# A change to a kernel

A Trainium2 kernel in raw Bass. Each change is traced through the code before it is run; then its result is given, and at the end why.

## The inputs

From the reference program:

~~~python
kernel_name = 'mk_macaron_d2_jaxref_r8_4f1001'
~~~

The reference program's inputs, by name, type and shape:

~~~text
L0_attn_hidden_states: float32 [4, 1024, 256]
L0_attn_Wq: float32 [2048, 256]
L0_attn_bq: float32 [2048]
L0_attn_Wk: float32 [512, 256]
L0_attn_bk: float32 [512]
L0_attn_Wv: float32 [512, 256]
L0_attn_bv: float32 [512]
L0_attn_Wo: float32 [256, 2048]
L0_ffn_weight: float32 [256, 256]
L0_ffn_bias: float32 [256]
L1_attn_w_qkv: float32 [256, 6144]
L1_attn_w_out: float32 [2048, 256]
L1_ffn_Wr: float32 [256, 1]
L1_ffn_br: float32 [1]
L1_ffn_W1: float32 [256, 1024]
L1_ffn_b1: float32 [1024]
L1_ffn_W2: float32 [1024, 256]
L1_ffn_b2: float32 [256]
~~~

## The kernel

This version passes the check below. Parts that the changes do not touch are left out, as marked.

~~~python
import concourse.bass as bass
from concourse import mybir
from contextlib import ExitStack
F32 = mybir.dt.float32
F32R = mybir.dt.float32r
BF16 = mybir.dt.bfloat16
ALU = mybir.AluOpType
ACT = mybir.ActivationFunctionType
AX = mybir.AxisListType
P = 128
B, S, D = 4, 1024, 256
KT = D // P
TB = S // P
NT = B * TB
H, HD = 16, 128
# ... lines 16 to 40 left out
        self.x = sb("x_resident", [P, NT, D], F32)
# ... lines 42 to 94 left out
TURN_JOBS = {5: ("X", 0), 6: ("X", 1), 7: ("X", 2), 8: ("X", 3)}
STEPS = {"QA": (QUANT_JOBS, 18), "QB": (QUANT_JOBS, 18), "FA": (ROUTED_JOBS, 55), "FB": (ROUTED_JOBS, 55), "X": (TURN_JOBS, 10)}
QUANT, ROUTED = ("QA", "QB"), ("FA", "FB")
ACT_TAKES = ("QT", "R", "T", "M1", "HX")
HIGHS = ("K", "Q", "V", "X", "G", "N", "TURN", "MADE")
# ... lines 100 to 102 left out
class Plan:
    def __init__(self, begin, end, rows, chain, tail, banks, own):
# ... lines 105 to 124 left out
        for kinds in (QUANT, ROUTED, ("X",)):
            for i, kb in enumerate([(k, b) for _, k, b in order if k in kinds]):
                self.no[kb] = i if kinds != ("X",) else kb[1]
        self.place, self.claim, self.high, self.by_dve, self.by_act, self.taker = {}, {}, {}, {}, {}, []
        for t in range(self.begin, self.end):
# ... lines 130 to 134 left out
            if self.job(t):
                self.count(*self.job(t))
# ... lines 137 to 140 left out
    def job(self, t):
        if t not in self.at:
            return None
        kind, b, s = self.at[t]
        if s not in STEPS[kind][0]:
            return None
        name, part = STEPS[kind][0][s]
        return name, self.no[kind, b], part
# ... lines 149 to 179 left out
        self.before = sb("before", [P, P], BF16)
# ... lines 181 to 307 left out
def act_evict(nc, act, c, t):
    if not c.plan.job(t - 1):
        return
    kind, v, part = c.plan.job(t - 1)
# ... lines 312 to 318 left out
    elif kind == "X":
# ... lines 320 to 370 left out
def dve_evict(nc, dve, sh, c, t):
    if not c.plan.job(t - 1):
        return
    kind, v, part = c.plan.job(t - 1)
# ... lines 375 to 378 left out
    if kind in ("X", "G"):
# ... lines 380 to 389 left out
    elif kind == "X":
# ... lines 391 to 393 left out
    elif kind == "G":
        nc.vector.tensor_reduce(c.zsum[:, 0:1], src[:, D:D + TB], AX.X, ALU.add).then_inc(c.f_zs, 1)
# ... lines 396 to 414 left out
def dve_statistics(nc, dve, sh, c, kind, b, s):
    no = c.plan.ln_no[kind, b]
    if s == 0:
        if kind == "FA":
            dve.wait_ge(c.q_add, 4 * c.plan.no["QB", b] + 4)
        elif kind == "X":
            dve.wait_ge(c.taken, c.plan.by_dve["SC", c.plan.no["FA", b], 3])
# ... lines 422 to 441 left out
def dve_background(nc, dve, sh, c, t):
# ... lines 443 to 450 left out
    if kind == "X" and 4 <= s < 8:
        part = s - 4
        if part >= 2:
            dve.wait_ge(c.made, c.plan.made("X", n, part - 2))
        for j in range(2):
            layernorm_tile(nc, sh, c.xs[:, part % 2, j * D:(j + 1) * D], c.x(b, 2 * part + j), 2 * part + j).then_inc(c.xs_set, 1)
    if kind in QUANT:
        if 5 <= s < 9:
            lo = 2 * (s - 5)
            dve.wait_ge(c.q_xn, TB * n + lo + 2)
            nc.vector.tensor_reduce(c.amax[:, lo:lo + 2], c.tiles[:, lo:lo + 2, :], AX.X, ALU.max,
# ... lines 462 to 472 left out
    if kind in ROUTED:
# ... lines 474 to 484 left out
        if s == 13:
            dve.wait_ge(c.took, c.plan.by_act["R", n, 1])
            nc.vector.tensor_reduce(c.peak[:], c.row, AX.X, ALU.max, negate=True).then_inc(c.f_nm, 1)
# ... lines 488 to 512 left out
def pe_background(nc, pe, sh, c, t):
    if not c.plan.job(t):
        return
    kind, v, part = c.plan.job(t)
    out = claim(pe, c, kind, v, part)
    if kind == "QT":
        pe.wait_ge(c.q_qb, 2 * v + part + 1)
        turned = out[:].bitcast(BF16).rearrange("p (t k d) -> p t k d", t=4, k=KT)
        for j in range(4):
            for k in range(KT):
                last = nc.tensor.transpose(turned[:, j, k, :], c.qb[:, 4 * part + j, k * P:(k + 1) * P], sh.identb[:])
# ... lines 524 to 529 left out
    elif kind == "X":
# ... lines 531 to 599 left out
def first_layer_phase(nc, sh, c, kv, a):
    with ExitStack() as ctx:
# ... lines 602 to 673 left out
        def _(dve):
# ... lines 675 to 682 left out
            link(nc.vector.tensor_reduce(wmax[:], w[:], AX.X, ALU.max, apply_absolute_value=True))
# ... lines 684 to 698 left out
            for h in range(2):
# ... lines 700 to 703 left out
                nc.vector.tensor_reduce(amax[:, at], xn[:, at, :], AX.X, ALU.max, apply_absolute_value=True).then_inc(s_amax, 1)
# ... lines 705 to 732 left out
        def _(act):
            act.wait_ge(s_kv, 16)
            nc.scalar.activation(wh, w_raw, ACT.Copy).then_inc(s_kvh, 1)
            for j in range(TB + 1):
                if j < TB:
                    if j % 4 == 0:
                        act.wait_ge(s_rec, j // 4 + 1)
                    nc.scalar.activation(qm[:, j, :], xn[:, j, :], ACT.Copy, scale=rec[:, j:j + 1], bias=MAGIC).then_inc(s_qm, 1)
                if j >= 1:
                    act.wait_ge(s_qm, j)
                    nc.scalar.activation(qb[:, j - 1, :], qm[:, j - 1, :], ACT.Copy, bias=-MAGIC).then_inc(s_qb, 1)
        @block.tensor
        def _(pe):
            pe.wait_ge(s_v, 7)
            for t in range(KT):
                for k in range(KT):
                    last = nc.tensor.transpose(ps_w[:, k * D + t * P:k * D + (t + 1) * P],
                                               wq[:, t, k * P:(k + 1) * P], sh.identb[:])
            last.then_inc(s_wt, 1)
            for t in range(KT):
                last = nc.tensor.transpose(ps_s[:, t * P:(t + 1) * P],
                                           wscale[:, t:t + 1].to_broadcast([P, P]), sh.ident[:])
            last.then_inc(s_wt, 1)
            idle_products(nc, sh, ps_y[-1][:].rearrange("p a d -> p (a d)"), wq[:].rearrange("p a d -> p (a d)"), 34)
            pe.wait_ge(s_v, 10)
            for h in range(2):
                pe.wait_ge(s_qb, 4 * h + 4)
                for j in range(4):
                    for k in range(KT):
                        last = nc.tensor.transpose(ps_t[h][:, j, k, :], qb[:, 4 * h + j, k * P:(k + 1) * P], sh.identb[:])
                last.then_inc(s_t, 1)
            for j in range(TB):
                if j % 4 == 0:
                    pe.wait_ge(s_qT, j // 4 + 1)
                for k in range(KT):
                    last = nc.tensor.matmul(ps_y[j // 2][:, j % 2, :], qT[:, j, k, :], sh.wqT[:, k, :],
                                            start=(k == 0), stop=(k == KT - 1))
                if j % 2:
                    last.then_inc(s_acc, 1)
LAG = 2
LOOP = 2 * H
MW = D + 2
KW = 2 * CH // 4
PK = 2 * HD
CHUNK = HD + 2
KROW = 4 * CHUNK
KVR = 6
BANKS = 7
NORM_FIRST = [-16, 11] + [LOOP * (b - 1) + 1 for b in range(2, B)]
NORM_AT = {first + 2 * part: (b, part) for b, first in enumerate(NORM_FIRST) for part in range(4)}
def kv_steps(v):
    b, p = divmod(v, 2)
    if p == 0 and b < 2:
        return [(LOOP - H - 1 if b else 1 - H) + i for i in range(TB)]
    return [LOOP * b + H * p - 23 + 2 * i for i in range(TB)]
def sums_lag(v):
    return 5 if v else 4
def linear_rows():
    rows, sums = {}, {}
    for v in range(2 * B):
        steps = kv_steps(v)
        for i, t in enumerate(steps):
            rows.setdefault(t, []).append(("KV", v, i))
            sums[t + sums_lag(v)] = v, i
        done = steps[-1] + sums_lag(v)
        rows.setdefault(done + 2, []).append(("TURN", v, 0))
        for i in range(4):
            rows.setdefault(done + 4 + 2 * i, []).append(("MADE", 2 * v + i // 2, i % 2))
    for t, (b, part) in NORM_AT.items():
        rows.setdefault(t, []).append(("N", b, part))
    return rows, sums
def step_claims(t):
    if 0 <= t < LOOP * B:
        yield ("QUERY", t), "phi", t + 1
    m = t - LAG
    if 0 <= m < LOOP * B:
        for j in range(3):
            yield ("OUT", m, j), "x", 3 * m + j + 1
        yield ("OUT", m, 3), "y3", m + 1
def linear_attention_phase(nc, sh, c, kv, a):
# ... lines 813 to 819 stand in the diff
        for kind, v, part in rows.get(t, []):
            if kind == "KV":
                kv_time[t] = len(kv_time), v, part
    made_time = {}
    for t in range(BEGIN, END + LAG):
        for kind, v, part in rows.get(t, []):
            if kind == "MADE":
                made_time[t] = 2 * v + part
    with ExitStack() as ctx:
        def sb(name, shape, dt):
            return ctx.enter_context(nc.sbuf_tensor(f"li_{name}", shape, dt))
        def pair(name, shape):
            return sb(f"{name}_hi", shape, F32R), sb(f"{name}_lo", shape, F32R)
        def sem(name):
            return sh.sem(f"li_{name}")
        xh, xl = c.xh, c.xl
        xs = sb("xn", [P, 2, PAIR], F32)
        wh, wl, bkv = kv.hi, kv.lo, kv.bias
        z = sb("z", [P, 3, 2 * PK], F32)
        ekk = sb("ekk", [P, 2, PK], F32)
        f = sb("f", [P, 2, CH], F32)
        ph, pl = pair("phi", [P, LAG + 1, CH])
        nil = sb("nil", [P, P], F32R)
        kvh, kvl = pair("kv", [P, KVR, KROW])
        kvs = sb("kvs", [P, 2, HD], F32)
        kvTh, kvTl = pair("kvT", [P, 2, HD])
        mh, ml = pair("m", [P, H, MW])
        wo_raw = sb("wo_raw", [P, CH], F32)
        woh, wol = pair("wo", [P, CH])
        wq_raw = sb("wq_raw", [P, 2, KT * HD], F32)
        wqh, wql = pair("wq", [P, 2, KT * HD])
        wq_kept = nc.dram_tensor("li_wq_kept", (H, 2, P, KT * HD), F32).ap()
        wo_kept = nc.dram_tensor("li_wo_kept", (2 * KVH, 2, P, CH), F32).ap()
        bias_in = sb("bias_in", [P, H], F32)
        bias = sb("bias", [P, 2, H], F32)
        norm = sb("norm", [P, TC], F32)
        rnorm = sb("rnorm", [P, 2, TC], F32)
        ybuf = sb("ybuf", [P, 2, D], F32)
        raw = sb("raw", [P, 2, D], F32)
        ps = ctx.enter_context(nc.psum_tensor("li_ps", [P, 8, CH], F32))
        c.begin(sh, "lc", plan, [ps[:, i, :] for i in range(BANKS)], lambda b: TB * b)
        c.first_x = 0
        ln = Ln(sh, "li")
        s_ones = sem("ones")
        s_xs, s_ek, s_phik, s_kvh, s_kl, s_kvs = (sem(n) for n in ("xs", "ek", "phik", "kvh", "kl", "kvs"))
        s_tile, s_den, s_sum_out = (sem(n) for n in ("tile", "den", "sum_out"))
        s_wo, s_woh, s_wol = (sem(n) for n in ("wo", "woh", "wol"))
        s_wq = [sem("wq0"), sem("wq1")]
        s_wqh, s_wql, s_bias_in, s_bias = (sem(n) for n in ("wqh", "wql", "bias_in", "bias"))
        s_wq_kept, s_wq_back = ([sem(f"{n}{i}") for i in range(2)] for n in ("wq_kept", "wq_back"))
        s_wo_kept, s_wo_back = sem("wo_kept"), sem("wo_back")
        s_q, s_uq, s_eq, s_f, s_ph, s_pl, s_y, s_norm, s_rn, s_x, s_y3, s_x3 = (sem(n) for n in (
            "q", "uq", "eq", "f", "ph", "pl", "y", "norm", "rn", "x", "y3", "x3"))
        s_raw = [sem("raw0"), sem("raw1")]
        s_split = sem("split")
        s_early, s_early_hi, s_early_lo = sem("early"), sem("early_hi"), sem("early_lo")
        aw = AttentionWeights(kv)
        c.own_emptied = {"phi": s_f, "x": s_x, "y3": s_y3}
        block = ctx.enter_context(nc.Block())
        def out_banks(m):
            at = plan.claim["OUT", m, 0] % BANKS
            n = min(TC, BANKS - at)
            yield slice(0, n), slice(at, at + n)
            if n < TC:
                yield slice(n, TC), slice(0, TC - n)
        def q_step(t):
            return 0 <= t < END
        def y_step(t):
            return LAG <= t < END + LAG
        def x_tile_of(m, j):
            return sh.x[:, m // LOOP * TB + m % 2 * TC + j, :]
        def ready(dve, kind, b):
            if kind == "QA":
                dve.wait_ge(sh.x_in[b], 16)
            if kind == "QB":
                dve.wait_ge(s_x, 3 * LOOP)
                dve.wait_ge(s_x3, LOOP)
        c.ready = ready
        chunks = lambda kvx, k: kvx[:, k % KVR, :].rearrange("p (c w) -> p c w", c=4)
        acc = ps[:, BANKS, :]
# ... lines 900 to 966 left out
        def _(pool):
# ... lines 968 to 984 left out
            for t in range(BEGIN, plan.end):
                if q_step(t - 1):
                    k = t - 1
                    pool.wait_ge(s_ph, k + 1)
                    nc.gpsimd.tensor_tensor(pl[:, k % (LAG + 1), :], f[:, k % 2, :], ph[:, k % (LAG + 1), :].bitcast(F32),
                                            ALU.subtract).then_inc(s_pl, 1)
                if y_step(t - 1):
                    m = t - 1 - LAG
# ... lines 993 to 1027 left out
        def _(act):
# ... lines 1029 to 1048 left out
            for t in range(BEGIN, plan.end):
                if q_step(t - 1):
                    act.wait_ge(s_f, t)
                    nc.scalar.activation(ph[:, (t - 1) % (LAG + 1), :], f[:, (t - 1) % 2, :], ACT.Copy).then_inc(s_ph, 1)
# ... lines 1053 to 1085 left out
                if y_step(t):
                    m = t - LAG
# ... lines 1088 to 1100 left out
        def _(dve):
# ... lines 1102 to 1124 left out
            def normalise(t):
                for b, first in enumerate(NORM_FIRST):
                    s = t - first + 5
                    if b and 0 <= s < 3:
                        if s == 0:
                            dve.wait_ge(c.q_add, 4 * plan.no["QA", b] + 4)
# ... lines 1131 to 1147 left out
            for t in range(BEGIN, plan.end):
# ... lines 1149 to 1165 left out
                if y_step(t):
                    m = t - LAG
# ... lines 1168 to 1179 left out
                if y_step(t):
                    m = t - LAG
# ... lines 1182 to 1186 left out
        def _(pe):
            def job(kind, v, part):
                out = claim(pe, c, kind, v, part)
                if kind == "N":
                    pe.wait_ge(s_xs, TB * v + 2 * part + 2)
                    for j in range(2):
                        for k in range(KT):
                            last = nc.tensor.transpose(out[:, k * 2 * P + j * P:k * 2 * P + (j + 1) * P],
                                                       xs[:, part % 2, j * D + k * P:j * D + (k + 1) * P], sh.ident[:])
                elif kind == "KV":
                    b, p = divmod(v, 2)
                    if p == 0 and part % 2 == 0:
                        pe.wait_ge(c.taken, by_dve["N", b, part // 2])
                    ts, ws = slice(part * P, (part + 1) * P), slice(p * 2 * PK, (p + 1) * 2 * PK)
                    for k in range(KT):
                        last = split3(nc, out[:], xh[:, b % 2, k, ts], xl[:, b % 2, k, ts], wh[:, k, ws], wl[:, k, ws],
                                      start=(k == 0), stop=(k == KT - 1))
                elif kind == "TURN":
                    pe.wait_ge(s_kvs, 2 * v + 2)
                    for j in range(2):
                        last = nc.tensor.transpose(out[:, j * HD:(j + 1) * HD], kvs[:, j, :], sh.ident[:])
                else:
                    pe.wait_ge(c.taken, by_dve["TURN", v // 2, 0])
                    i = 2 * v + part
                    if i < 2 * KVH:
                        pe.wait_ge(s_wol, i + 1)
                    else:
                        pe.wait_ge(s_wo_back, 32 * (i - 2 * KVH + 1))
                    last = split3(nc, out[:], kvTh[:, v % 2, :], kvTl[:, v % 2, :], woh[:], wol[:], start=True, stop=True)
                last.then_inc(c.made, 1)
# ... lines 1217 to 1230 left out
            for t in range(BEGIN, plan.end):
                if q_step(t):
# ... lines 1233 to 1238 left out
                    for k in range(KT):
                        ws = slice(k * HD, (k + 1) * HD)
                        last = split3(nc, c.own_bank(("QUERY", t)), wqh[:, t // 2 % 2, ws], wql[:, t // 2 % 2, ws],
                                      xh[:, t // LOOP % 2, k, ts], xl[:, t // LOOP % 2, k, ts], start=(k == 0), stop=(k == KT - 1))
                    last.then_inc(s_q, 1)
                if y_step(t):
                    m = t - LAG
                    head = m // 2 % H
                    pe.wait_ge(s_pl, m + 1)
                    if m % 4 == 0:
                        pe.wait_ge(c.taken, by_dve["MADE", m // LOOP * KVH + head // GQ, head // 2 % 2])
                    for j in range(TC):
                        wait_emptied(pe, c, plan.claim["OUT", m, j])
                        ts = slice(j * P, (j + 1) * P)
                        last = split3(nc, c.own_bank(("OUT", m, j))[:, 0:MW], ph[:, m % (LAG + 1), ts], pl[:, m % (LAG + 1), ts],
# ... lines 1254 to 1257 left out
                for kind, v, part in rows.get(t, []):
                    job(kind, v, part)
# ... lines 1260 to 1297 left out
def turned_tile(t):
    u, slot = divmod(t, TB)
    back, i = (u - 1, slot + TB - 2) if slot < 2 else (u, slot - 2)
    return (back, i) if 0 <= back < UNITS else None
# ... lines 1302 to 1306 left out
def attention_phase(nc, sh, c, kv, a, out):
    heads = {u: head_jobs(u) for u in range(-1, UNITS + 1)}
    plan = Plan(0, SLOTS + TB, lambda t: attention_rows(heads, t),
                [("QB", 1, 4), ("FA", 1, 0), ("X", 1, 0), ("QB", 2, 0), ("FA", 2, 0), ("X", 2, 0), ("FB", 0, TB * H + TB),
                 ("QB", 3, 0), ("FA", 3, 0), ("X", 3, 0), ("FB", 1, 2 * TB * H + TB), ("FB", 2, 3 * TB * H + TB)], [], 3, turns_at)
    made, high, by_dve, by_act = plan.made, plan.high, plan.by_dve, plan.by_act
    w_in = a["attn_w"]
    with ExitStack() as ctx:
# ... lines 1315 to 1335 left out
        s_spill, s_back = sem("spill"), sem("back")
# ... lines 1337 to 1350 left out
        (f_tA, f_hotT, f_got, f_fh, f_fl, f_z, f_zs, f_zi, f_wt, f_hid, f_hide, f_hx, f_g, f_gh, f_gl, f_m2, f_o, f_oh, f_ol, f_sc,
         f_out) = (sem(f"last_{n}") for n in (
            "turned", "hotT", "got", "fh", "fl", "z", "zs", "zi", "wt", "hid", "hid_out", "hx", "g", "gh", "gl", "m2", "o", "oh",
# ... lines 1354 to 1371 left out
        def ready(dve, kind, b):
            if kind == "QB" and b == 3:
# ... lines 1374 to 1446 left out
                    nc.gpsimd.sem_inc(s_split, 1)
                    return
                if part in (LAST_W1, LAST_W2):
                    hi, lo = last_weight(part, v)
                    if v >= 4:
                        pool.wait_ge(s_score, TB * UNITS)
                    elif part == LAST_W1:
                        pool.wait_ge(s_score, TB * (UNITS - 1))
                    else:
                        pool.wait_ge(s_o, 2 * (UNITS - 2))
                    k = last_order[part, v] + 1
                    if len(hi.shape) == 3:
                        src, none = src.rearrange("p (k d) -> p k d", k=KT), nil3
                    nc.gpsimd.tensor_tensor(hi, src, none, ALU.add).then_inc(f_whi, 1)
                    pool.wait_ge(f_whi, k)
                    nc.gpsimd.tensor_tensor(lo, src, hi.bitcast(F32), ALU.subtract).then_inc(f_w, 1)
                    pool.wait_ge(f_w, k)
                    nc.gpsimd.sem_inc(s_split, 1)
                    return
                if part == WV:
                    hi, lo = aw.parts(part, v)
                    src, none = src.rearrange("p (k d) -> p k d", k=KT), nil3
                    if v >= 2:
                        pool.wait_ge(c.made, made("V", v // 2 - 1, 3))
                else:
                    hi, lo = aw.parts(part, v)
                    if v >= 1:
                        kind, last = {WK: ("K", 1), WQ: ("Q", 1), WO: ("Y", 3)}[part]
                        pool.wait_ge(c.made, made(kind, v - 1, last))
                nc.gpsimd.tensor_tensor(hi, src, none, ALU.add).then_inc(s_wh[part], 1)
                pool.wait_ge(s_wh[part], splits(part, v))
                nc.gpsimd.tensor_tensor(lo, src, hi.bitcast(F32), ALU.subtract).then_inc(s_w[part], 1)
                pool.wait_ge(s_w[part], splits(part, v))
                nc.gpsimd.sem_inc(s_split, 1)
            for t in range(plan.begin, plan.end):
                for part, v in pieces(t):
                    split(part, v)
                    n += 1
                pool_background(nc, pool, sh, c, t)
                if t == SLOTS + 3:
                    ln_rstd(nc, pool, sh, ln, 0, 4, 0)
            ln_rstd(nc, pool, sh, ln, 1, 4, 4)
            pool.wait_ge(f_l, 2)
            for j in range(TB):
                pool.wait_ge(f_half, j + 1)
                x = c.x(LB, j)
                nc.gpsimd.tensor_tensor(x, x, half_tile(j), ALU.add).then_inc(f_x, 1)
        @block.scalar
        def _(act):
            def probT_high(u, i, half):
                act.wait_ge(s_pT, 2 * TB * u + 2 * i + half + 1)
                nc.scalar.activation(ph[:, i // TC, 4 * half:4 * half + 4, (i % TC) * P:(i % TC + 1) * P],
                                     c.turned_bank(2 * TB * u + 2 * i + half), ACT.Copy).then_inc(s_ph, 1)
            def job_high(u, slot, late=False):
                for at, kind, v, part, behind in heads[u]:
                    if kind == "Y" or behind != late or slot not in (None, at + late):
                        continue
                    act.wait_ge(c.made, made(kind, v, part))
                    src = c.bank(kind, v, part)[:]
                    if kind == "K":
                        nc.scalar.activation(kh[:, v % 2, part * CH:(part + 1) * CH], src, ACT.Copy).then_inc(c.high, 1)
                    elif kind == "Q":
                        nc.scalar.activation(qh[:, part * CH:(part + 1) * CH], src, ACT.Copy, scale=SC).then_inc(c.high, 1)
                    else:
                        nc.scalar.activation(head_pair(vh, v, part), src.rearrange("p (t a d) -> p t a d", t=2, a=2),
                                             ACT.Copy).then_inc(c.high, 1)
            def out_high(u, half):
                act.wait_ge(s_o, 2 * u + half + 1)
                nc.scalar.activation(oh, ps_o[:], ACT.Copy).then_inc(s_oh, 1)
            for t in range(plan.begin, plan.end):
                if t == 0:
                    job_high(-1, None)
                if t >= SLOTS + TB:
                    continue
                u, slot = divmod(t, TB)
                has_last, has_own = u >= 1, u < UNITS
                turned = turned_tile(t)
                if turned:
                    back, i = turned
                    probT_high(back, i, 0)
# ... lines 1527 to 1540 stand in the diff
            def hot_turned(h):
                act.wait_ge(f_tA, h + 1)
                nc.scalar.activation(c.hotT[:, 4 * h:4 * h + 4, :].rearrange("p t d -> p (t d)"), ps_job[1 + h][:],
                                     ACT.Copy).then_inc(f_hotT, 1)
            for j in range(TB):
                act.wait_ge(f_xn, j + 1)
                if j >= 4:
                    act.wait_ge(f_x, j - 3)
                nc.scalar.activation(half_tile(j), c.tiles[:, j, :], ACT.Copy, scale=0.5).then_inc(f_half, 1)
            hot_turned(0)
            act.wait_ge(f_got, 1)
            nc.scalar.activation(c.fh, got, ACT.Copy).then_inc(f_fh, 1)
            hot_turned(1)
            act.wait_ge(f_peak, 1)
            nc.scalar.activation(c.ex[:], c.logit[:], ACT.Exp, bias=c.peak[:, 0:1]).then_inc(f_e, 1)
            act.wait_ge(f_x, TB)
            nc.scalar.activation(gelu[:, 0, 0:1], c.one, ACT.Gelu).then_inc(f_g, 1)
            for h in range(2):
                act.wait_ge(f_hid, h + 1)
                nc.scalar.activation(c.hid[:, h * CH:(h + 1) * CH], ps_s[0][:, h * CH:(h + 1) * CH], ACT.Copy).then_inc(f_hide, 1)
            act.wait_ge(f_g, 1)
            for h in range(2):
                act.wait_ge(f_hx, h + 1)
                for j in range(4):
                    nc.scalar.activation(gelu[:, 4 * h + j, :], ps_job[1 + h][:, j * P:(j + 1) * P], ACT.Gelu,
                                         bias=c.b1[:, 4 * h + j:4 * h + j + 1]).then_inc(f_g, 1)
                act.wait_ge(f_g, 4 * h + 5)
                nc.scalar.activation(c.gh[:, 4 * h:4 * h + 4, :], gelu[:, 4 * h:4 * h + 4, :], ACT.Copy).then_inc(f_gh, 1)
            act.wait_ge(f_o, 1)
            nc.scalar.activation(c.ofh, c.o[:], ACT.Copy).then_inc(f_oh, 1)
        @block.vector
        def _(dve):
            def probT_low(u, i, half):
                dve.wait_ge(s_ph, 2 * TB * u + 2 * i + half + 1)
                at = (slice(None), i // TC, slice(4 * half, 4 * half + 4), slice((i % TC) * P, (i % TC + 1) * P))
                nc.vector.tensor_tensor(pl[at], c.turned_bank(2 * TB * u + 2 * i + half), ph[at].bitcast(F32),
                                        ALU.subtract).then_inc(s_pl, 1)
            def job_low(u, slot, late=False):
                for at, kind, v, part, behind in heads[u]:
                    if behind != late or slot not in (None, at + late):
                        continue
                    src = c.bank(kind, v, part)[:]
                    if kind == "Y":
                        dve.wait_ge(c.made, made(kind, v, part))
                        for j in range(2):
                            tile = 2 * part + j
                            x = c.x(v // H, tile)
                            last = nc.vector.scalar_tensor_tensor(x, src[:, j * D:(j + 1) * D], rinv[:, v % 2, tile:tile + 1],
                                                                  x, ALU.mult, ALU.add)
                        last.then_inc(c.taken, 1)
                        continue
                    dve.wait_ge(c.high, high[kind, v, part])
                    if kind == "K":
                        at_ = (slice(None), v % 2, slice(part * CH, (part + 1) * CH))
                        nc.vector.tensor_tensor(kl[at_], src, kh[at_].bitcast(F32), ALU.subtract).then_inc(c.taken, 1)
                    elif kind == "Q":
                        at_ = (slice(None), slice(part * CH, (part + 1) * CH))
                        nc.vector.scalar_tensor_tensor(ql[at_], src, SC, qh[at_].bitcast(F32), ALU.mult,
                                                       ALU.subtract).then_inc(c.taken, 1)
                    else:
                        nc.vector.tensor_tensor(head_pair(vl, v, part), src.rearrange("p (t a d) -> p t a d", t=2, a=2),
                                                head_pair(vh, v, part).bitcast(F32), ALU.subtract).then_inc(c.taken, 1)
            def out_low(u, half):
                dve.wait_ge(s_oh, 2 * u + half + 1)
                nc.vector.tensor_tensor(ol, ps_o[:], oh.bitcast(F32), ALU.subtract).then_inc(s_ol, 1)
            def inverse(u, half):
                dve.wait_ge(s_exp, TB * u + TC * half + TC)
                at = (slice(None), u % 2, slice(TC * half, TC * half + TC))
                nc.vector.reciprocal(rinv[at], rsum[at]).then_inc(s_rinv, 1)
            def last_statistics(h):
                dve.wait_ge(c.taken, by_dve["Y", UNITS - 1, 2 * h + 1])
                for j in range(4 * h, 4 * h + 4):
                    nc.vector.bn_stats(sh.stats[:, j, :], c.x(LB, j)).then_inc(ln.stats, 1)
                dve.wait_ge(ln.stats, 4 * h + 4)
                aggregate(nc, dve, sh, ln.mv, h, 4, 4 * h)
            def last_logits(h):
                dve.wait_ge(ln.rstd, h + 1)
                for j in range(4 * h, 4 * h + 4):
                    layernorm_tile(nc, sh, c.tiles[:, j, :], c.x(LB, j), j).then_inc(f_xn, 1)
                for j in range(4 * h, 4 * h + 4):
# ... lines 1621 to 1638 left out
            def last_layer():
# ... lines 1640 to 1655 left out
                nc.vector.tensor_reduce(c.peak[:], row[:], AX.X, ALU.max, negate=True).then_inc(f_peak, 1)
# ... lines 1657 to 1663 left out
                nc.vector.tensor_reduce(c.zsum[:, 0:1], ps_job[0][:, 0:TB], AX.X, ALU.add).then_inc(f_zs, 1)
# ... lines 1665 to 1683 left out
            for t in range(plan.begin, plan.end):
# ... lines 1685 to 1690 left out
                turned = turned_tile(t)
                if turned:
                    back, i = turned
                    probT_low(back, i, 0)
                job_low(u, slot, late=True)
                dve_evict(nc, dve, sh, c, t)
                if has_own:
                    dve.wait_ge(s_score, TB * u + slot + 1)
                    nc.vector.tensor_reduce(nmax[:, slot:slot + 1], ps_s[slot % 2][:], AX.X, ALU.max,
                                            negate=True).then_inc(s_max, 1)
                if turned:
                    probT_low(back, i, 1)
# ... lines 1703 to 1718 left out
        def _(pe):
            def job(u, slot):
                for at, kind, v, part, _ in heads[u]:
                    if slot not in (None, at):
                        continue
                    out = claim(pe, c, kind, v, part)[:]
                    if kind in ("K", "Q"):
                        wpart, xpar = {"K": WK, "Q": WQ}[kind], v // H % 2
                        if part == 0:
                            wait_split(pe, wpart, v)
                        if kind == "K" and part == 0 and v % H == 0 and v:
                            pe.wait_ge(c.taken, by_dve["X", v // H, 3])
                        for k in range(KT):
                            last = split3(nc, out, wh[:, wpart, k * HD:(k + 1) * HD], wl[:, wpart, k * HD:(k + 1) * HD],
                                          xh[:, xpar, k, part * CH:(part + 1) * CH], xl[:, xpar, k, part * CH:(part + 1) * CH],
                                          start=(k == 0), stop=(k == KT - 1))
                    elif kind == "V":
                        xpar = 2 * v // H % 2
                        if part == 0:
                            wait_split(pe, WV, 2 * v + 1)
                        for j in range(2):
                            ts = slice((2 * part + j) * P, (2 * part + j + 1) * P)
                            for k in range(KT):
                                last = split3(nc, out[:, j * 2 * HD:(j + 1) * 2 * HD], xh[:, xpar, k, ts], xl[:, xpar, k, ts],
                                              wvh[:, k, :], wvl[:, k, :], start=(k == 0), stop=(k == KT - 1))
                    else:
                        if part % 2 == 0:
                            pe.wait_ge(s_ol, 2 * v + part // 2 + 1)
                        if part == 0:
                            wait_split(pe, WO, v)
                        for j in range(2):
                            at_ = slice((2 * (part % 2) + j) * P, (2 * (part % 2) + j + 1) * P)
                            last = split3(nc, out[:, j * D:(j + 1) * D], oh[:, at_], ol[:, at_],
                                          wh[:, 2, :], wl[:, 2, :], start=True, stop=True)
                    last.then_inc(c.made, 1)
            def scores(u, i):
                if i % TC == 0:
                    pe.wait_ge(c.taken, by_dve["Q", u, i // TC])
                at = slice(i * P, (i + 1) * P)
                for half in range(NC):
                    ks = slice(half * CH, (half + 1) * CH)
                    last = split3(nc, ps_s[i % 2][:, ks], qh[:, at], ql[:, at], kh[:, u % 2, ks], kl[:, u % 2, ks],
                                  start=True, stop=True)
                last.then_inc(s_score, 1)
            def turn(u, i, half):
                number = 2 * TB * u + 2 * i + half
                wait_emptied(pe, c, plan.claim["TURNED", number])
                turned = c.turned_bank(number)
                for j in range(4):
                    kt = 4 * half + j
                    last = nc.tensor.transpose(turned[:, j, :], prob[:, i % 2, kt * P:(kt + 1) * P], sh.ident[:])
                last.then_inc(s_pT, 1)
            def values(u, half, kt):
                last = split3(nc, ps_o[:], vh[:, kt, head_slot(u), :], vl[:, kt, head_slot(u), :],
                              ph[:, half, kt, :], pl[:, half, kt, :], start=(kt == 0), stop=(kt == TB - 1))
                if kt == TB - 1:
                    last.then_inc(s_o, 1)
            def values_part(u, slot, j):
                if slot < 2 and u >= 1:
                    if slot == 0 and j == 0:
                        pe.wait_ge(c.taken, by_dve["V", (u - 1) // 2, 3])
                    values(u - 1, 0, 2 * (slot + 2) + j)
                elif 2 <= slot < 6 and u >= 1:
                    if slot == 2 and j == 0:
                        pe.wait_ge(s_pl, 2 * TB * u)
                        pe.wait_ge(s_ol, 2 * u - 1)
                    values(u - 1, 1, 2 * (slot - 2) + j)
                elif slot >= 6 and u < UNITS:
                    if slot == 6 and j == 0:
                        pe.wait_ge(s_pl, 2 * TB * u + 2 * TC)
                        pe.wait_ge(c.taken, by_dve["V", u // 2, 1])
                        if u >= 1:
                            pe.wait_ge(s_ol, 2 * u)
                    values(u, 0, 2 * (slot - 6) + j)
            for t in range(plan.begin, plan.end):
                if t == 0:
                    job(-1, None)
                if t >= SLOTS + TB:
                    continue
                u, slot = divmod(t, TB)
                has_last, has_own = u >= 1, u < UNITS
                turned = turned_tile(t)
                if turned:
                    back, i = turned
                    pe.wait_ge(s_exp, TB * back + i + 1)
                    turn(back, i, 0)
                if has_own:
                    if TB * u + slot >= 2:
                        pe.wait_ge(s_exp, TB * u + slot - 1)
                    scores(u, slot)
                values_part(u, slot, 0)
                if turned:
                    turn(back, i, 1)
                values_part(u, slot, 1)
                job(u, slot)
                pe_background(nc, pe, sh, c, t)
            def rows_out(h):
                pe.wait_ge(f_l, h + 1)
                for j in range(4 * h, 4 * h + 4):
                    last = nc.tensor.transpose(row[:, j * P:(j + 1) * P], c.logit[:, j:j + 1].to_broadcast([P, P]), sh.ident[:])
                last.then_inc(f_row, 1)
            def gather(h):
                pe.wait_ge(f_hot, 4 * h + 4)
                for k in range(KT):
                    for j in range(4 * h, 4 * h + 4):
                        last = nc.tensor.matmul(got[:, k, :], c.tiles[:, j, k * P:(k + 1) * P], c.hot[:, j, :],
                                                start=(j == 0), stop=(j == TB - 1))
                if h:
                    last.then_inc(f_got, 1)
                for j in range(4):
                    last = nc.tensor.transpose(ps_job[1 + h][:, j * P:(j + 1) * P], c.hot[:, 4 * h + j, :], sh.ident[:])
                last.then_inc(f_tA, 1)
            pe.wait_ge(s_exp, TB * UNITS)
            rows_out(0)
            pe.wait_ge(s_pl, 2 * TB * UNITS)
            pe.wait_ge(c.taken, max(by_dve.values()))
            pe.wait_ge(c.took, max(by_act.values()))
            idle_products(nc, sh, ps_job[0][:], sh.wqT[:].rearrange("p k d -> p (k d)"), 20)
            rows_out(1)
            idle_products(nc, sh, ps_job[0][:], sh.wqT[:].rearrange("p k d -> p (k d)"), 24)
            gather(0)
            idle_products(nc, sh, ps_job[0][:], sh.wqT[:].rearrange("p k d -> p (k d)"), 20)
            gather(1)
            pe.wait_ge(f_fl, 1)
            pe.wait_ge(f_peak, 1)
            pe.wait_ge(f_cmp, 23)
            for m in range(4):
                pe.wait_ge(f_w, last_order[LAST_W1, 2 * m + 1] + 1)
                for k in range(KT):
                    last = split3(nc, ps_s[0][:, m * D:(m + 1) * D], c.fh[:, k, :], c.fl[:, k, :], *last_weight(LAST_W1, 2 * m + k),
                                  start=(k == 0), stop=(k == KT - 1))
                if m % 2:
                    last.then_inc(f_hid, 1)
            pe.wait_ge(f_es, 1)
            nc.tensor.matmul(ps_job[0][:, 0:TB], c.one.to_broadcast([P, P]), c.ex[:], start=True, stop=True).then_inc(f_z, 1)
            for h in range(2):
                pe.wait_ge(f_hide, h + 1)
                pe.wait_ge(f_hotT, h + 1)
                for j in range(4):
                    last = nc.tensor.transpose(ps_job[1 + h][:, j * P:(j + 1) * P], c.hid[:, (4 * h + j) * P:(4 * h + j + 1) * P],
                                               sh.ident[:])
                last.then_inc(f_hx, 1)
            for h in range(2):
                pe.wait_ge(f_gl, h + 1)
                for i in range(4 * h, 4 * h + 4):
                    pe.wait_ge(f_w, last_order[LAST_W2, i] + 1)
                    last = split3(nc, ps_o[:, 0:D], c.gh[:, i, :], c.gl[:, i, :], *last_weight(LAST_W2, i),
                                  start=(i == 0), stop=(i == FT - 1))
            last.then_inc(f_m2, 1)
            pe.wait_ge(f_ol, 1)
            for j in range(TB):
                at = ps_s[j // 4][:, j % 4 * D:(j % 4 + 1) * D]
                nc.tensor.matmul(at, c.hotT[:, j, :], c.ofl, start=True, stop=False)
                nc.tensor.matmul(at, c.hotT[:, j, :], c.ofh, start=False, stop=True).then_inc(f_sc, 1)
def build(nc, a, out):
    with ExitStack() as ctx:
        sh = Shared(nc, ctx)
        c = Chain(nc, sh, lambda name, shape, dt: ctx.enter_context(nc.sbuf_tensor(f"ch_{name}", shape, dt)))
        kv = KvWeights(nc, ctx)
        first_layer_phase(nc, sh, c, kv, a)
        linear_attention_phase(nc, sh, c, kv, a)
        sh.recycle()
        attention_phase(nc, sh, c, kv, a, out)
def kernel(**inputs):
    import numpy as np
    import concourse.bacc as bacc
    from concourse.bass_utils import run_bass_kernel_spmd as run
    def tr(name):
        return np.asarray(inputs[name])
    pairs = [(name, slice(p * 2 * HD, (p + 1) * 2 * HD)) for p in range(2) for name in "kv"]
    kv_w = np.concatenate([tr(f"L0_attn_W{name}")[at] for name, at in pairs])
    arrays = {
        "x": tr("L0_attn_hidden_states").reshape(B * S, D),
        "ffn_w": tr("L0_ffn_weight"),
        "ffn_b": tr("L0_ffn_bias"),
        "lin_kv_w": kv_w.reshape(2 * KVH * HD, KT, P).transpose(2, 1, 0).reshape(P, KT * 2 * KVH * HD),
        "lin_kv_b": np.concatenate([tr(f"L0_attn_b{name}")[at] for name, at in pairs]),
        "lin_q_w": tr("L0_attn_Wq").reshape(H, HD, KT, P).transpose(0, 3, 2, 1).reshape(H, P, KT * HD),
# ... lines 1897 to 1917 left out
~~~

## The check

Each version is built for the chip and then run in the instruction-level simulator with its race detector on. The run must end, and the outputs must be finite and agree with the reference within bounds. A version can fail by a data race, a semaphore race, a deadlock, NaN or inf, wrong values, a read of memory that it has not written, or a refusal by the build. The simulator fills memory that was never written with NaN and refuses most reads of bytes that still belong to an earlier tile. The race detector takes semaphore waits and drains, with what follows from them, as order. Queue order serves between TensorE's matmuls and transposes, except in the row-tile case below; on another engine it does not order a compute instruction's write after an earlier compute instruction's read, whatever the distance. It also counts as data races, when nothing orders them, two engines on one PSUM bank and 32-partition quadrant, reads included; two matmuls from different row tiles of one tiling mode into one bank and quadrant; and two Pool instructions in which different Q7 cores both read or both write the same 16 partitions, the cores being counted from each operand's start partition. A wait on an engine's compute instruction covers its earlier compute instructions. Most reads of SBUF or PSUM bytes last written under another tensor's name are refused, padding included.

## Change 1, to the kernel above

~~~diff
--- before.py
+++ after.py
@@ -813,7 +813,7 @@
     rows, sums = linear_rows()
     BEGIN, END = NORM_FIRST[0] - 6, LOOP * B
     plan = Plan(BEGIN, END + LAG + 2, lambda t: rows.get(t, []),
-                [("QA", 1, -17), ("QA", 2, 9), ("QA", 3, 0), ("QB", 0, LOOP + LAG + 2), ("FA", 0, 0), ("X", 0, 3 * LOOP + 1)], [], BANKS, step_claims)
+                [("QA", 1, -17), ("QA", 2, 0), ("QA", 3, 0), ("QB", 0, LOOP + LAG + 2), ("FA", 0, 0), ("X", 0, 3 * LOOP + 1)], [], BANKS, step_claims)
     made, high, by_dve = plan.made, plan.high, plan.by_dve
     kv_time = {}
     for t in range(BEGIN, END):
@@ -1527,14 +1527,14 @@
                 job_high(u, slot, late=True)
                 act_evict(nc, act, c, t)
                 act_background(nc, act, c, t)
-                if turned:
-                    probT_high(back, i, 1)
                 if has_own:
                     act.wait_ge(s_max, TB * u + slot + 1)
                     if t == 0:
                         act.wait_ge(s_spill, 16)
                     nc.scalar.activation(prob[:, slot % 2, :], ps_s[slot % 2][:], ACT.Exp, bias=nmax[:, slot:slot + 1],
                                          accum_out=rsum[:, u % 2, slot:slot + 1]).then_inc(s_exp, 1)
+                if turned:
+                    probT_high(back, i, 1)
                 if slot in (1, 5) and has_last:
                     out_high(u - 1, slot // TC)
                 job_high(u, slot)
~~~

### Trace

1. Hunk 1 lowers the earliest step of `("QA", 2, ...)` from 9 to 0 in the linear-attention plan. It touches the placement of the chain jobs, hence the claims on the 7 ring banks and the wait values taken from `plan`. Hunk 2, in the attention phase's ScalarE stream, moves `probT_high(back, i, 1)` from before the `ACT.Exp` activation to after it. It touches `prob`, `ph`, `rsum`, `ps_s`, the turned banks, and `s_pT`, `s_ph`, `s_max`, `s_exp`.

2. Hunk 1, placement. QA takes 18 steps, so QA 1 from -17 fills -17..0. The placing code (lines 105 to 124) is left out. If a start is the larger of the previous end and the given step, QA 2's start moves from 9 to 1, and QA 3, QB 0, FA and X start earlier too.

3. Hunk 1, dependencies. Does anything move ahead of its source? `ready` for QA waits `sh.x_in[b]` and for QB waits `s_x >= 96` and `s_x3 >= 32`. Those come from m = 0..31, at t up to 34, before QB 0's floor of 36. `normalise` for b = 2 reaches s = 0 at t = 28 and waits for QA 2, which ends at 24. For b = 3 it is t = 60, after QA 3. X stays above its floor of 97, past batch 2's queries at t = 64..95. Waits and banks are computed from the plan. Whether statistics buffers are shared between `normalise` and the chain is in left-out lines; no fault is shown by the printed ones.

4. Hunk 2, can the new order deadlock? The Exp waits `s_max`. VectorE raises it after `probT_low(back, i, 0)`, the late job and the eviction, and after `s_score`; `probT_low(back, i, 1)` comes later. TensorE issues `scores(u, slot)` before `turn(back, i, 1)`. Nothing ahead of `s_max` in these printed lines needs this step's half 1 of `ph`, so no cycle is seen here.

5. Hunk 2, counts. `s_ph` is still incremented for half 0 and then half 1 on ScalarE, and `s_exp` once per step. The values 2·TB·u + 2·i + half + 1 keep their order, so each wait still names its own producer.

6. Hunk 2, the bytes of `prob`. Exp at step t writes `prob[:, slot % 2, :]`, all 1024 columns. `turn(back, i, half)` reads `prob[:, i % 2, kt * P:...]` for kt = 4·half..4·half+3. `turned_tile` gives i = slot - 2, or i = slot + 6 for slot < 2, so i % 2 equals slot % 2 on every turned step. Which wait keeps Exp(t) behind the second half's reads?

7. Run t = 2: u = 0, slot = 2, (back, i) = (0, 0), buffer 0. TensorE runs `turn(0, 0, 0)`, making `s_pT` 1; then `scores(0, 2)`, making `s_score` 3; then `values_part`; then `turn(0, 0, 1)`, reading buffer 0 columns 512..1023 and making `s_pT` 2. ScalarE formerly ran `probT_high(0, 0, 1)`, whose `s_pT >= 2` covered those reads before Exp. Now Exp(2) is preceded by `s_pT >= 1` only, then `s_max >= 3`.

8. Does `s_max >= 3` imply the second turn? It follows `s_score >= 3`, and `scores` is issued ahead of `turn(0, 0, 1)`. A wait on an engine's compute instruction covers its earlier compute instructions, not later ones. `act_evict` concerns `c.plan.job(t - 1)`, made on TensorE at step t - 1, also earlier; `job_high(..., late=True)` likewise takes a product issued before this step's turns. `act_background` is mostly left out, but step t - 1 is likely the latest it can need. The reverse direction, `turn`'s `s_exp >= TB*back + i + 1`, asks only for Exp(0).

9. The same holds at t = 10 (u = 1, slot 2, tile (1, 0), buffer 0) and at the last step with both `turned` and `has_own`: every turned step with its own scores leaves write and read unordered. The overlap is 512 fp32 columns on 128 partitions. Besides the race, the transpose could pick up tile t's exponentials in place of tile t - 2's.

10. Weighing: hunk 1 shows no fault in the printed lines. Hunk 2 drops the only visible order between TensorE's second-half reads of `prob` and ScalarE's overwrite of that buffer. Wrong values are possible on some schedules, but the missing order exists on all of them, so the race detector should report a data race on `prob` first.

Verdict before the run: it fails with a data race (chance of passing: 3 in 100).

### Result

The version failed with a data race.

~~~text
RaceCondition: Single-core race (core 0)
WRITE(x_resident) without proper synchronization with prior op READ(x_resident) which is PE instruction #3682, but this WRITE is only synchronized with PE instructions through #3681.
Prior Instruction I-25784 :  PE Matmult wait:S[ac_taken]>=7 out=[dt.float32@at_ps_job0_set:[[512, 128], [1, 128]]] in=[dt.float32@ident_set:[[128, 128], [1, 128]], dt.float32@x_resident_set+6656:[[8192, 128], [1, 128]]] start_tensor_calc=True stop_tensor_calc=True is_transpose=True tile_size=(128, 128) tile_position=(0, 0) 
Current Instruction I-14768 : ACT Activation wait:S[at_max]>=3 out=[dt.float32@x_resident_set+6144:[[8192, 128], [1, 1024]], dt.float32@at_row_sum_set+2:[[16, 128], [1, 1]]] in=[dt.float32@at_ps_s0_set:[[1024, 128], [1, 1024]], dt.float32@at_neg_max_set+2:[[8, 128], [1, 1]], 1, 0] func=ActivationFunctionType.Exp  update:S[at_exp]++1
~~~

## Trying a fix

Step 7 found it: the write is Exp(2), held by `at_max` >= 3, over 1024 columns from offset 6144; the read is `turn(0, 0, 1)`, whose first transpose takes offset 6656, column 512. PE #3682 therefore follows #3681, the last instruction covered. The Exp needs its own `s_pT` wait.

~~~diff
--- before.py
+++ after.py
@@ -1532,4 +1532,6 @@
                     if t == 0:
                         act.wait_ge(s_spill, 16)
+                    if turned:
+                        act.wait_ge(s_pT, 2 * TB * back + 2 * i + 2)
                     nc.scalar.activation(prob[:, slot % 2, :], ps_s[slot % 2][:], ACT.Exp, bias=nmax[:, slot:slot + 1],
                                          accum_out=rsum[:, u % 2, slot:slot + 1]).then_inc(s_exp, 1)
~~~

On every turned step Exp now waits for the second half's transposes, the count that `probT_high(back, i, 1)` waits for, and still runs ahead of that copy. TensorE reaches those transposes without needing this Exp or this copy, so no cycle appears, and no increment is added. What remains is a fault of hunk 1 in shared statistics or wrong values, which left-out lines could hide; since the race was met in the later attention phase, that looks less likely. Chance of passing: 88 in 100.

The patched version passed the check.

The patched version passed the check, and it was not run on a chip. The added `s_pT` wait cures the fault: it orders the second-half reads before the Exp on turned steps with scores of their own. It gives up the overlap of the Exp with those transposes, while the Exp stays ahead of `probT_high(back, i, 1)`. Hunk 1 of the change stayed in, but no run tested it alone.

## Why change 1 failed

The deciding rule is the check's: a wait on an engine's compute instruction covers that instruction and its earlier compute instructions, not later ones. Before the change, `probT_high(back, i, 1)` stood ahead of the Exp, and its own `act.wait_ge(s_pT, ...)` protected `prob`. The Trainium skill's architecture overview says engines run in parallel and unsynchronised access to the same memory is a real hazard. A chip could therefore transpose new exponentials in place of tile 0's; how often was not measured.

The trace in hindsight. The forecast was right. Steps 7 and 8 decided it and hold. Step 2's placements rest on the unseen `Plan` code ("If a start is the larger of the previous end and the given step"). Step 8 takes `act_background` partly on unseen lines; the message confirms that nothing there gave the order. The patched version keeps `("QA", 2, 0)` and passes, so the doubt left in step 3 brought no failure in this check.

To carry over. When an instruction that overwrites a reused buffer is moved ahead of another call on its engine, check whether that call held the only wait covering the other engine's reads of the old contents. Compare where the remaining wait's producer stands in the reader's issue order.
